# A change to a kernel

A Trainium2 kernel in raw Bass. Each change is traced through the code before it is run; then its result is given, and at the end why.

## The inputs

From the reference program:

~~~python
kernel_name = 'mk_pixart_resid_d4_seqx_r8_c10e00'
~~~

The reference program's inputs, by name, type and shape:

~~~text
x: float32 [64, 64, 128]
ctx_1024: float32 [64, 64, 128]
condB_tau: float32 [64]
fside_BxS2_0: float32 [64, 64]
condB_pt: float32 [64]
_lenS2: int32 [64]
L0_xcond_Wq: float32 [128, 128]
L0_xcond_bq: float32 [128]
L0_xcond_Wk: float32 [128, 128]
L0_xcond_bk: float32 [128]
L0_xcond_Wv: float32 [128, 128]
L0_xcond_bv: float32 [128]
L0_xcond_Wo: float32 [128, 128]
L0_xcond_bo: float32 [128]
L0_ffn_g_info: float32 [12, 2, 128]
L0_ffn_W_qkv: float32 [128, 384]
L0_ffn_W_proj: float32 [128, 128]
L0_ffn_b_proj: float32 [128]
L1_xcond_Wq: float32 [128, 128]
L1_xcond_bq: float32 [128]
L1_xcond_Wk: float32 [128, 128]
L1_xcond_bk: float32 [128]
L1_xcond_Wv: float32 [128, 128]
L1_xcond_bv: float32 [128]
L1_xcond_Wo: float32 [128, 128]
L1_xcond_bo: float32 [128]
L1_ffn_Wg: float32 [128, 8]
L1_ffn_We: float32 [128, 128]
L1_ffn_be: float32 [128]
L2_xcond_W_a: float32 [128, 128]
L2_xcond_W_c: float32 [128, 256]
L2_ffn_gate_w: float32 [128, 8]
L2_ffn_sh_gate: float32 [128, 256]
L2_ffn_sh_up: float32 [128, 256]
L2_ffn_sh_down: float32 [256, 128]
L2_ffn_rt_gate: float32 [8, 128, 256]
L2_ffn_rt_up: float32 [8, 128, 256]
L2_ffn_rt_down: float32 [8, 256, 128]
L3_xcond_Wq: float32 [128, 128]
L3_xcond_bq: float32 [128]
L3_xcond_Wk: float32 [128, 128]
L3_xcond_bk: float32 [128]
L3_xcond_Wv: float32 [128, 128]
L3_xcond_bv: float32 [128]
L3_xcond_Wo: float32 [128, 128]
L3_xcond_bo: float32 [128]
L3_ffn_Wr: float32 [8, 128]
L3_ffn_br: float32 [8]
L3_ffn_W1: float32 [8, 512, 128]
L3_ffn_b1: float32 [8, 512]
L3_ffn_W2: float32 [8, 128, 512]
L3_ffn_b2: float32 [8, 128]
~~~

## The kernel

This version passes the check below. Parts that the changes do not touch are left out, as marked.

~~~python
from contextlib import ExitStack
import numpy as np
import concourse.bass as bass
from concourse import mybir
from concourse.alu_op_type import AluOpType as ALU
ACT = mybir.ActivationFunctionType
AX = mybir.AxisListType
F32 = mybir.dt.float32
BF16 = mybir.dt.bfloat16
I32 = mybir.dt.int32
U32 = mybir.dt.uint32
B, S, D = 64, 64, 128
H, E = 16, 8
G = H // 2
TOK = B * S
TILES = TOK // 128
CHUNK = 512
# ... lines 18 to 22 left out
NE = 8
CAP = TOK // NE
WINDOW, DEV_POW = 16.0, 128.0
BIG = float(2 ** 60)
SLOTS = -(-(TOK // 128 + 8 - 1) // 4) * 4
TWO_ONES = float(np.array([0x3F803F80], np.uint32).view(np.float32)[0])
UNIT = 4
UNITS = B // UNIT
RG = 4
# ... lines 32 to 38 stand in the diff
for _n, _w in CST:
    CST_AT[_n] = CST_COLS
    CST_COLS += _w
def constants():
    p = np.arange(128)
# ... lines 44 to 46 left out
    parts = {
        "ident": np.eye(128),
        "v_mask": key_copy[:, None] == lane_copy[None, 0:16],
        "add_left": (add_row < 6) & (add_row // 3 == add_col),
        "head4": head[:, None] % HPR == np.arange(HPR)[None, :],
        "heads_pad": np.concatenate([np.zeros((128, 16)), head[:, None] == np.arange(H)[None, :], np.zeros((128, 16))], axis=1),
        "heads_rep": head[:, None] == p[None, :] % H,
        "mean_h": (p[:, None] // H == np.arange(CHUNKS)[None, :]) * (-0.5 / H),
        "first_w": NE - np.arange(NE)[None, :] + 0 * p[:, None],
# ... lines 56 to 63 stand in the diff
        "slot_no": np.arange(SLOTS)[None, :] + 0 * p[:, None],
        "row_no": 128 * (SLOTS + np.arange(TILES))[None, :] + p[:, None],
        "spare_row": 128 * np.arange(SLOTS)[None, :] + p[:, None],
    }
    return np.concatenate([parts[n] for n, _ in CST], axis=1).astype(np.float32)
def wait_reuse(eng, semaphore, value):
    if not isinstance(value, int) or value > 0:
        eng.wait_ge(semaphore, value)
def pipeline(eng, count, period, lag, step):
    first = -(-max(lag + 1, period) // period)
    for k in range(first * period):
        step(k, k // period, k % period, lambda l, k=k: k - l >= 0)
    with eng.Fori(first, count // period) as turn:
# ... lines 77 to 83 left out
def build(nc, a, out):
    ctx = ExitStack()
    with ctx:
        def sb(name, shape, dt=F32):
            return ctx.enter_context(nc.sbuf_tensor(name, shape, dt))
# ... lines 89 to 92 left out
        X = sb("X", [128, TILES, D])
        ctxT = sb("ctxT", [128, TOK])
        QT = sb("QT", [128, TILES * (D + 2)])
        ROW = [D + 2, D + 1]
# ... lines 97 to 102 left out
        def const(name, rows=128):
            return cst[0:rows, CST_AT[name]:CST_AT[name] + dict(CST)[name]]
        ident = const("ident")
        v_mask = const("v_mask")
        head4 = const("head4")
        heads_pad = const("heads_pad")
        heads_rep = const("heads_rep")
        mean_h = const("mean_h")
        first_w = const("first_w")
# ... lines 112 to 119 stand in the diff
        slot_no = const("slot_no")
        row_no = const("row_no")
        spare_row = const("spare_row")
        gcol = sb("gcol", [128, 2])
# ... lines 124 to 127 left out
        REG_ROWS = HPR * REG
# ... lines 129 to 150 left out
        rt = sb("rt", [128, 4, NE, TILES])
# ... lines 152 to 157 left out
        logit = sb("logit", [128, NE, TILES])
        oh = sb("oh", [128, NE, TILES])
# ... lines 160 to 165 left out
        xl = [work[1][:, 2 * CHUNK + TPC * (D + 2) * i:2 * CHUNK + TPC * (D + 2) * (i + 1)] for i in range(2)]
# ... lines 167 to 172 left out
        gate = sb("gate", [128, 4, TILES])
        guide_pad = gate[:, :, :].rearrange("p j t -> p (j t)")[:, 0:3 * H]
        ones128 = sb("ones128", [128, 128])
# ... lines 176 to 189 left out
        rw = sb("rw", [128, 2, NE])
        rb = sb("rb", [128, NE])
# ... lines 192 to 197 left out
        slot_row = sb("slot_row", [128, SLOTS], I32)
# ... lines 199 to 203 left out
        by_row = lambda x, m: x[:, 0:TPC * ROW[m]].rearrange("p (t d) -> p t d", d=ROW[m])
# ... lines 205 to 211 left out
        XS_ROWS = NE * TOK + (SLOTS - TILES) * 128
        xs_dram = [nc.dram_tensor(f"xs_dram{m}", [XS_ROWS, ROW[m]], F32).ap() for m in range(2)]
        ys_dram = nc.dram_tensor("ys_dram", [SLOTS * 128 + TOK, D], F32).ap()
        ps_sc = pb("ps_sc", RG)
        ps_pt = pb("ps_pt", 2)
        psT = pb("psT", 1)
# ... lines 218 to 220 left out
        last_xT = [ctxT[:, 2560 + 512 * i:3072 + 512 * i] for i in range(3)]
        psS = [ps_sc[:, 512 * i:512 * i + 512] for i in range(2)]
        psP = [ps_sc[:, 1024 + 512 * i:1536 + 512 * i] for i in range(2)]
        psO = [ps_pt[:, 512 * i:512 * i + 512] for i in range(2)]
# ... lines 225 to 275 left out
        route_pe = sem("route_pe")
        logit_half = sem("logit_half")
        logit_ready = sem("logit_ready")
# ... lines 279 to 309 left out
        group_step = sem("group_step")
        group_scan = sem("group_scan")
        group_rank = sem("group_rank")
        placed = sem("placed")
        counted = sem("counted")
# ... lines 315 to 320 stand in the diff
        group_norm = sem("group_norm")
        row_norm = sem("row_norm")
        row_norm_v = sem("row_norm_v")
        pair_turned = sem("pair_turned")
        pair_xT = sem("pair_xT")
        pair_logits = sem("pair_logits")
        logits_kept = sem("logits_kept")
        experts_loaded = sem("experts_loaded")
        tiles_loaded = [sem(f"tiles_loaded{i}") for i in range(2)]
# ... lines 330 to 348 left out
        e_y = sem("e_y")
        b2_loaded = sem("b2_loaded")
        ones_again = sem("ones_again")
# ... lines 352 to 361 stand in the diff
        g_loaded = sem("g_loaded")
        sim_step = sem("sim_step")
        sim_pe = sem("sim_pe")
# ... lines 365 to 388 left out
        SHARED_LN = [2, 3, 4, 5, 6]
        MOE = [(5, 256, SLOTS, 0), (7, 512, SLOTS, SLOTS)]
# ... lines 391 to 396 left out
        def _(sp):
            sp.dma_start(ctxT[:, 0:1024], a["ctxT"][:, 0:1024]).then_inc(ctx_first, 16)
            sp.dma_start(cst[:, :], a["cst"]).then_inc(cst_loaded, 16)
            sp.dma_start(tau_b[:, :], a["condB_tau"].rearrange("(o b) -> o b", o=1).broadcast_to([128, B])).then_inc(side_loaded, 16)
# ... lines 401 to 408 left out
            sp.dma_start(bo[:, :, :].rearrange("p l d -> p (l d)"), a["bo"].broadcast_to([128, 4 * D])).then_inc(w_loaded, 16)
            for l in range(1, 4):
                sp.dma_start(W[l][:, :, :], a["W"][l].rearrange("j d e -> d j e")).then_inc(w_loaded, 16)
            for q in range(4):
                sp.dma_start(X[:, 8 * q:8 * q + 8, :], xv[:, 8 * q:8 * q + 8, :]).then_inc(x_loaded, 16)
            sp.dma_start(w1f[:, 0:NE], a["L1_ffn_Wg"]).then_inc(w1f_loaded, 16)
            sp.dma_start(w1f[:, NE:NE + D], a["L1_ffn_We"]).then_inc(w1f_loaded, 16)
            sp.dma_start(be[:, :], a["L1_ffn_be"].broadcast_to([128, D])).then_inc(w1f_loaded, 16)
# ... lines 417 to 419 left out
            for h in range(2):
                sp.dma_start(gcols[64 * h:64 * h + 64, 0, :], a["pt2"][h:h + 1, :].broadcast_to([64, TILES])).then_inc(l2_loaded, 16)
            sp.dma_start(rw[:, 0, :], a["L2_ffn_gate_w"]).then_inc(mw_loaded, 16)
            sp.dma_start(rw[:, 1, :], a["L3_ffn_WrT"]).then_inc(mw_loaded, 16)
            sp.dma_start(rb[:, :], a["L3_ffn_br"].broadcast_to([128, NE])).then_inc(mw_loaded, 16)
            def zero_rows(m):
# ... lines 426 to 428 left out
                sp.dma_start(xs_dram[m].rearrange("(t p r) d -> p t (r d)", p=128, r=2),
                             zeros.unsqueeze(1).broadcast_to([128, n, 2 * ROW[m]])).then_inc(zeroed, 16)
            wmaskb_by_tile = [wmaskb[32 * j:32 * j + 32, :] for j in range(2)]
            sp.wait_ge(delta_split, 5)
            for r in range(RG):
                for h in range(2):
                    for j in range(3):
                        at = 32 * r + 3 * h + j
# ... lines 437 to 456 left out
            def mixture(m):
                ln, F, tiles, before = MOE[m]
# ... lines 459 to 473 left out
                else:
# ... lines 475 to 479 left out
                    for e in range(NE):
                        at = NE * n + 512 * e
                        sp.wait_ge(pv_ready, units_before[3] + -(-(at + 512) // vb_unit))
                        sp.dma_start(wv[:, at:at + 512].rearrange("p (j d) -> p j d", j=4),
                                     a["L3_ffn_W2T"][e].rearrange("(j p) d -> p j d", p=128)).then_inc(experts_loaded, 16)
                    sp.wait_ge(staged, 2 * units_before[4])
                    sp.dma_start(b2_all, a["L3_ffn_b2"].broadcast_to([128, NE * D])).then_inc(b2_loaded, 16)
                sp.wait_ge(place_step, PLACE_STEPS[m + 1])
                rows = [sp.alloc_register(f"row{m}{i}") for i in range(4)]
# ... lines 489 to 502 stand in the diff
                for q in range(4):
                    sp.dma_start(QT[:, 0:TOK].rearrange("p (t d) -> p t d", d=D)[:, 8 * q:8 * q + 8, :],
                                 ys_rows[:, 8 * q:8 * q + 8, :]).then_inc(rows_back[q], 16)
# ... lines 506 to 508 left out
            for q in range(4):
                sp.wait_ge(x_updated, TILES * 7 + 8 * q + 8)
                sp.dma_start(ov[:, 8 * q:8 * q + 8, :], X[:, 8 * q:8 * q + 8, :]).then_inc(stored, 16)
            sp.wait_ge(stored, 64)
        @block.gpsimd
        def _(pool):
            pool.memset(ones128[:, :], 1.0).then_inc(consts_ready, 1)
# ... lines 516 to 518 left out
            pool.tensor_copy(add_l[:, :], const("add_left")).then_inc(consts_ready, 1)
            pool.wait_ge(half_ready, 1)
            for i in range(2):
                rows = slice(64 * i, 64 * i + 64)
                pool.wait_ge(consts_ready, 2 + 2 * i)
                pool.memset(v_groups[rows, :, 1 - i, :], 0.0).then_inc(consts_ready, 1)
                pool.memset(v_groups[rows, :, i, E], 1.0).then_inc(consts_ready, 1)
            pool.wait_ge(consts_ready, 6)
            def attention(l):
                wb = units_before[l]
                pool.wait_ge(w_loaded, W_DMAS * 16)
                def stage(u):
# ... lines 531 to 533 left out
                    for h in range(2):
                        at = (u * UNIT + 2 * h) * S
                        pool.tensor_tensor(
                            by_head[:, 2 * h:2 * h + 2, :, :],
                            KT[:, at:at + 2 * S].rearrange("p (b k) -> p b k", k=S).unsqueeze(2).broadcast_to([128, 2, HPR, S]),
                            head4.unsqueeze(1).unsqueeze(3).broadcast_to([128, 2, HPR, S]), ALU.mult).then_inc(staged, 1)
                def add_bias(u):
                    t = 2 * u
                    pool.tensor_tensor(X[:, t:t + 2, :], X[:, t:t + 2, :], bo[:, l, :].unsqueeze(1).broadcast_to([128, 2, D]),
# ... lines 543 to 548 left out
                add_bias(1)
                for u in range(2, UNITS):
                    stage(u)
# ... lines 552 to 561 stand in the diff
                        pool.wait_ge(scored, q + 1)
# ... lines 563 to 573 stand in the diff
                    pool.wait_ge(q_ready, CHUNKS + c + 1)
                    q = QT[:, CHUNK * c:CHUNK * c + CHUNK]
                    pool.tensor_tensor(sq[c], q, q, ALU.mult).then_inc(squared, 1)
# ... lines 577 to 583 left out
                pool.partition_all_reduce(ext[:, 2:4], ext[:, 0:2], CHUNKS, bass.bass_isa.ReduceOp.max).then_inc(sim_pool, 2)
# ... lines 585 to 610 left out
            def mixture(m):
                ln, F, tiles, before = MOE[m]
                if m == 0:
                    pool.wait_ge(x_updated, TILES * 4)
# ... lines 615 to 622 stand in the diff
                    pool.wait_ge(e_y, before + k + 1)
                    pool.sem_inc(slot_free, 1)
                    pool.indirect_dma_start(ys_dram[:, :], bass.IndirectOffsetOnAxis(to_row[u // 4][:, u % 4:u % 4 + 1], 0),
                                            ys[u // 4][:, 128 * (u % 4):128 * (u % 4) + 128], None).then_inc(rows_out[u // 4], 16)
                pipeline(pool, tiles, 8, 0, put_back)
# ... lines 628 to 630 left out
            for i in range(2):
                rows = slice(64 * i, 64 * i + 64)
                if i == 1:
                    pool.wait_ge(ones_again, 2)
                pool.memset(v_groups[rows, :, 1 - i, :], 0.0).then_inc(ones_again, 1)
                pool.memset(v_groups[rows, :, i, E], 1.0).then_inc(ones_again, 1)
# ... lines 637 to 640 left out
        def _(v):
# ... lines 642 to 645 left out
            def split3(x, parts, counter, n):
                v.tensor_copy(parts[:, 0, :], x[:, 1, :]).then_inc(counter, 1)
                v.wait_ge(counter, n + 1)
                v.tensor_tensor(x[:, 2, :], x[:, 1, :], parts[:, 0, :], ALU.subtract).then_inc(counter, 1)
# ... lines 650 to 652 left out
                v.tensor_tensor(x[:, 1, :], x[:, 2, :], parts[:, 1, :], ALU.subtract).then_inc(counter, 1)
# ... lines 654 to 657 left out
            def windows():
# ... lines 659 to 665 left out
                v.tensor_scalar(wmask[:, 0, :], idx_row[0:64, :], winb[:, 2:3], -BIG, ALU.is_lt, ALU.mult).then_inc(win_step, 1)
                v.wait_ge(win_step, 5)
                v.tensor_scalar(wmask[:, 1, :], idx_row[0:64, :], winb[:, 3:4], -BIG, ALU.is_gt, ALU.mult).then_inc(win_step, 1)
                v.wait_ge(win_step, 6)
                v.tensor_tensor(wmaskb[:, :], wmask[:, 0, :], wmask[:, 1, :], ALU.min).then_inc(win_step, 1)
                v.tensor_scalar(gcols[:, 1, :], gcols[:, 0, :], idx_col, None, ALU.subtract).then_inc(gcol_step, 1)
# ... lines 672 to 677 left out
            def tile_stats(ln, t):
# ... lines 679 to 682 left out
                v.bn_stats(stats[:, bass.ds(t, 1), :].rearrange("p o c -> p (o c)"),
                           X[:, bass.ds(t, 1), :].rearrange("p o d -> p (o d)")).then_inc(stats_ready, 1)
# ... lines 685 to 705 left out
            def newton(ts, counter, n, done, j):
# ... lines 707 to 713 left out
                v.scalar_tensor_tensor(nmr[:, ts], lnw[:, 0, ts], -0.5, rstd[:, ts], ALU.mult, ALU.mult).then_inc(done, 1)
            def normalise_half(ln, k, u):
# ... lines 716 to 718 left out
                for j in range(TPC // 2, TPC):
                    t = k * TPC + j
                    v.tensor_scalar(xn[u][:, j, :], X[:, bass.ds(t, 1), :].rearrange("p o d -> p (o d)"),
                                    rstd[:, bass.ds(t, 1)], nmr[:, bass.ds(t, 1)], ALU.mult, ALU.add).then_inc(xn_half, 1)
            def take_values(l, c, slot):
                v.wait_ge(v_proj, CHUNKS * l + c + 1)
                v.tensor_copy(v_groups[0:64, bass.ds(c * CHUNKS * G, CHUNKS * G), 0, 0:E],
                              psO[slot][0:64, :].rearrange("p (g d) -> p g d", d=E)).then_inc(v_ready, 1)
# ... lines 727 to 735 left out
            def prepare(l, ln, tau):
                def step(k, turn, u, live):
                    if live(0):
                        normalise_half(ln, k, u)
                    if live(1):
                        s = (u + 1) % 2
                        v.wait_ge(xt_in_psum, CHUNKS * ln + k)
                        v.tensor_copy(xts[s][:, :], (psT, psY)[s][:, :]).then_inc(xt_ready, 1)
# ... lines 744 to 755 left out
            def attention(l):
                wb = units_before[l]
                masked = l == 1
                def scores(u):
# ... lines 760 to 763 left out
                    for t in range(2):
                        v.tensor_reduce(mx4[:, :, HPR * t:HPR * t + HPR], sc[:, :, HPR * t:HPR * t + HPR], AX.X,
# ... lines 766 to 771 left out
                    for t in range(2):
                        g = slice(HPR * t, HPR * t + HPR)
                        v.wait_ge(max_ready, 2 * n + t + 1)
                        v.tensor_tensor(pr[:, t], sc[:, :, g], mx4[:, :, g].unsqueeze(3).broadcast_to([128, RG, HPR, S]),
                                        ALU.subtract).then_inc(shifted, 1)
                def values(u):
# ... lines 778 to 787 stand in the diff
                    v.tensor_tensor(o_rows[:, :].rearrange("p (g d) -> p g d", d=E), o[:, :, 0:E],
                                    rden[:, :].unsqueeze(2).broadcast_to([128, 2 * H, E]), ALU.mult).then_inc(ots_ready, 1)
                def mix_registers(u):
# ... lines 791 to 808 left out
                for u in range(UNITS + 3):
                    if u < UNITS:
# ... lines 811 to 813 left out
                    elif l == 0 and u == UNITS:
                        windows()
                        guides()
                    elif masked and u < UNITS + 2:
                        mix_registers(u - 2)
                    if l == 3 and u == UNITS:
# ... lines 820 to 885 stand in the diff
                v.wait_ge(group_norm, 16)
# ... lines 887 to 896 stand in the diff
                v.wait_ge(zeroed, 32)
                def rows(k):
                    for t in range(k * TPC + TPC // 2, k * TPC + TPC):
                        v.tensor_scalar(rows_of_x[0][:, t, 0:D], X[:, t, :], rstd[:, t:t + 1], nmr[:, t:t + 1],
                                        ALU.mult, ALU.add).then_inc(xn_half, 1)
                v.wait_ge(norm_ready, 2 * 5 + 2)
                rows(0)
                rows(1)
                for k in range(2 * GROUPS + 2):
# ... lines 906 to 912 stand in the diff
                        v.wait_ge(score_act, q + 1)
                        ts = slice(8 * q, 8 * q + 8)
                        v.tensor_scalar(rows_of_x[0][:, ts, D + 1], gate[:, 2, ts], 0.5, 0.5, ALU.mult, ALU.add).then_inc(scored, 1)
                        place(0, q)
                    if k + 2 < CHUNKS:
                        rows(k + 2)
# ... lines 919 to 922 left out
            def shared_hidden(c):
                for j in range(2):
# ... lines 925 to 927 left out
                    v.tensor_tensor(sh_h[c % 2][j][:, :], sc2[j][:, :], psP[j][:, :], ALU.mult).then_inc(sh_hid, 1)
            def shared_add(c):
                v.wait_ge(sh_out, c + 1)
                xc = X[:, c * TPC:c * TPC + TPC, :].rearrange("p t d -> p (t d)")
                v.tensor_tensor(xc, psO[0][:, :], xc, ALU.add).then_inc(sh_added, 1)
            def classes():
# ... lines 934 to 951 left out
                v.tensor_reduce(ext[:, 0:1], sim, AX.XY, ALU.max).then_inc(sim_step, 1)
                v.tensor_reduce(ext[:, 1:2], sim, AX.XY, ALU.min, negate=True).then_inc(sim_step, 1)
# ... lines 954 to 956 left out
                v.tensor_scalar(simr, psT[0:CHUNKS, :], ext[:, 3:4], ext[:, 4:5], ALU.add, ALU.is_gt).then_inc(sim_step, 1)
# ... lines 958 to 964 left out
                v.tensor_tensor(clsb[:, 5, :], clsb[:, 1, :], clsb[:, 0, :], ALU.subtract).then_inc(neg_ready, 1)
# ... lines 966 to 1024 left out
            def routing():
                n = 0
                by_tile = lambda x: x.rearrange("p e t -> p t e")
# ... lines 1028 to 1046 left out
                flat = lambda j: rt[:, j, :, :].rearrange("p e t -> p (e t)")
# ... lines 1048 to 1119 left out
            def mixture(m):
                ln, F, tiles, before = MOE[m]
# ... lines 1122 to 1221 left out
        def _(act):
# ... lines 1223 to 1228 left out
            def normalise(ln, k, u):
                wait_reuse(act, xt_in_psum, CHUNKS * ln + k - 1)
                tiles = TPC // 2 if ln in SHARED_LN else TPC
# ... lines 1232 to 1258 left out
            def attention(l):
# ... lines 1260 to 1277 left out
                def four_roots(j):
                    ts = slice(4 * j, 4 * j + 4)
# ... lines 1280 to 1410 left out
            def mixture(m):
                ln, F, tiles, before = MOE[m]
                def rows(k):
# ... lines 1414 to 1478 left out
        def _(pe):
            pe.wait_ge(w0_loaded, 32)
            as_bf16 = cst[:, 0:256].bitcast(BF16)
            def keep_clock(bank, n):
                for _ in range(n):
                    pe.matmul(bank, as_bf16[:, 0:128], as_bf16, start=True, stop=True)
# ... lines 1485 to 1523 left out
            def attention(l):
# ... lines 1525 to 1534 left out
                def scores(u):
# ... lines 1536 to 1538 left out
                    for r in range(RG):
                        rows = slice(32 * r, 32 * r + (3 if masked else 6))
# ... lines 1541 to 1550 left out
                    for t in range(2):
                        for b in range(2):
                            at = (UNIT * u + 2 * t + b) * S
                            for r in range(RG):
                                rows = slice(32 * r, 32 * r + 32)
# ... lines 1556 to 1559 left out
                def turn(u, c):
# ... lines 1561 to 1563 left out
                    for r in range(RG):
                        at = 1024 * (c // 2) + 256 * r + 128 * (c % 2)
# ... lines 1566 to 1568 left out
                def values(u, c):
# ... lines 1570 to 1574 left out
                    for r in range(RG):
                        g = 2 * r + j
                        for b in range(2):
                            at = 512 * c + 128 * r + 64 * b
# ... lines 1579 to 1601 left out
                def turn_pair(p):
                    pe.wait_ge(row_norm, 2 * p + 2)
                    for t in range(2):
# ... lines 1605 to 1614 stand in the diff
                    if u < UNITS:
                        scores(u)
                    if u == 0:
                        if masked:
                            pe.wait_ge(reg_masked, REG_STEPS)
                        keep_clock(psO[1], 18)
                    if u == UNITS:
                        pe.wait_ge(shifted, 2 * (wb + UNITS))
                    if u >= UNITS:
                        keep_clock(psS[0], 5)
# ... lines 1625 to 1628 left out
                    if 1 <= u <= UNITS:
                        turn(u - 1, 0)
                        turn(u - 1, 1)
                        values(u - 1, 0)
                        turn(u - 1, 2)
                    if u >= 2:
# ... lines 1635 to 1642 stand in the diff
                        values(u - 1, 2)
                        values(u - 1, 3)
                if l == 3:
                    last_groups()
                elif l == 0:
                    keep_clock(psS[0], 18)
                elif l == 2:
                    pe.wait_ge(l2_loaded, 80)
                    keep_clock(psS[0], 4)
# ... lines 1652 to 1658 stand in the diff
                mm.then_inc(pair_turned, 1)
# ... lines 1660 to 1701 stand in the diff
                wait_reuse(pe, xt_ready, CHUNKS * ln + k - 1)
                for j in range(TPC):
                    mm = pe.transpose((psT, psY)[u][:, 128 * j:128 * j + 128], xn[u][:, j, :], ident)
                mm.then_inc(xt_in_psum, 1)
            def ranks():
                pe.wait_ge(route_step, 5)
                cols = oh[:, :, :].rearrange("p e t -> p (e t)")
                pe.matmul(psO[0][:, 0:256], ones128[:, :], cols, start=True, stop=True).then_inc(rank_ready, 1)
                pe.matmul(psO[1][:, 0:256], upto, cols, start=True, stop=True).then_inc(rank_ready, 1)
            def project_a(c):
                wait_reuse(pe, a_ready, c - 1)
                pe.matmul(psP[c % 2][:, :], wa[:, 0, :], ctxT[:, c * CHUNK:c * CHUNK + CHUNK], start=True, stop=True).then_inc(a_in_psum, 1)
            def mix_ctx(c):
                pe.wait_ge(a_ready, CHUNKS)
                wait_reuse(pe, z_ready, c - 1)
                for t in range(TPC * c, TPC * c + TPC):
                    at = 128 * (t % TPC)
# ... lines 1719 to 1777 left out
            def mixture(m):
                ln, F, tiles, before = MOE[m]
# ... lines 1780 to 1788 left out
                def logits(c):
                    pe.wait_ge(xt_ready, CHUNKS * ln + c + 1)
                    if c % 2 == 0 and c > 0:
                        pe.wait_ge(logit_ready, c // 2)
                        pe.wait_ge(group_step, GROUP_STEPS * (c // 2 - 1) + 6)
                    for j in range(TPC):
                        at = 32 * (c % 2) + NE * j
# ... lines 1796 to 1798 left out
                def shared_in(c):
                    for j in range(2):
                        for half, ps, made, free in ((0, psS, sh_gate, sh_act), (1, psP, sh_up, sh_hid)):
                            wait_reuse(pe, free, 2 * c + j - 1)
                            at = NE * 512 + 256 * half + 128 * j
                            pe.matmul(ps[j][:, :], wv[:, at:at + 128], KT[:, c * CHUNK:c * CHUNK + CHUNK],
                                      start=True, stop=True).then_inc(made, 1)
                def shared_down(c):
                    pe.wait_ge(sh_hid, 2 * c + 2)
                    wait_reuse(pe, sh_added, c)
                    for t in range(TPC):
                        for j in range(2):
                            at = (NE + 1) * 512 + 128 * j
# ... lines 1812 to 1814 left out
                if m == 0:
# ... lines 1816 to 1829 left out
                    pe.wait_ge(placed, GROUPS)
                    count(0, psO[1][:, 128:128 + NE])
                    for c in range(GROUPS, CHUNKS + 1):
                        if c < CHUNKS:
                            shared_in(c)
                        if c > GROUPS:
                            shared_down(c - 1)
# ... lines 1837 to 1845 stand in the diff
                pe.wait_ge(place_step, PLACE_STEPS[m + 1])
                w_out_at = (NE + 1) * 512 + 256 if m == 0 else NE * IN_COLS[1]
                experts = [pe.alloc_register(f"expert{m}{i}") for i in range(4)]
                expert_in = lambda i: pe.snap(experts[i], min_val=0, max_val=NE - 1)
                def expert_step(k, turn, u, live):
                    s = u % 2
                    if live(0):
                        if m == 0:
                            pe.wait_ge(e_scaled, k + 1)
                        elif u % 4 == 0:
                            pe.wait_ge(tiles_loaded[u // 4], 64 * (tiles // 8) * m + 64 * (turn + 1))
                        wait_reuse(pe, e_xT, before + k - 1)
                        pe.transpose((psT, psY)[s][:, 0:128], by_row(xl[u // 4], m)[:, u % 4, 0:D], ident).then_inc(e_turned, 1)
# ... lines 1859 to 1878 left out
            def classes():
# ... lines 1880 to 1898 left out
                pe.matmul(psT[0:CHUNKS, :], mean_h, n2[4][:, :], start=True, stop=True).then_inc(sim_pe, 1)
                for c in range(5, CHUNKS):
                    own(c)
            def registers():
# ... lines 1903 to 1907 left out
                def step(k, turn, u, live):
                    s, r = u, (u + 1) % 2
                    if live(0):
# ... lines 1911 to 1913 left out
                        for b in range(4):
                            at = k * 4 * S + S * b
                            for g in range(RG):
                                rows = slice(32 * g, 32 * g + 32)
# ... lines 1918 to 1931 left out
                    if live(2):
# ... lines 1933 to 1935 left out
                        by_group = Pt[s][:, 0:4 * RG * REG_ROWS].rearrange("p (b g q) -> p g b q", b=4, g=RG)
# ... lines 1937 to 2018 left out
~~~

## The check

Each version is built for the chip and then run in the instruction-level simulator with its race detector on. The run must end, and the outputs must be finite and agree with the reference within bounds. A version can fail by a data race, a semaphore race, a deadlock, NaN or inf, wrong values, a read of memory that it has not written, or a refusal by the build. The simulator fills memory that was never written with NaN and refuses most reads of bytes that still belong to an earlier tile.

## Change 1, to the kernel above

~~~diff
--- before.py
+++ after.py
@@ -32,7 +32,8 @@
 HPR = H // RG
 CST = [("ident", 128), ("v_mask", 16), ("add_left", 128), ("head4", HPR), ("heads_pad", 48),
        ("heads_rep", 128), ("mean_h", 8), ("first_w", NE), ("not_first", 256), ("upto", 128), ("below", 128),
-       ("not_first8", 64), ("region", 64), ("idx_row", 64),
+       ("not_first8", 64), ("not_first12", 96), ("not_first4", 32), ("region8", 64), ("region12", 96), ("region4", 32),
+       ("idx_row", 64),
        ("idx_col", 1), ("half_f", 128), ("slot_no", SLOTS), ("row_no", TILES), ("spare_row", SLOTS)]
 CST_AT = {}
 CST_COLS = 0
@@ -56,8 +57,8 @@
         "not_first": np.tile(np.arange(TILES) > 0, NE)[None, :] + 0 * p[:, None],
         "upto": p[:, None] <= p[None, :],
         "below": -1.0 * (p[:, None] > p[None, :]),
-        "not_first8": np.tile(np.arange(8) > 0, NE)[None, :] + 0 * p[:, None],
-        "region": (p[:, None] == 0) * (np.repeat(np.arange(NE) * TOK, 8)[None, :] - 1.0),
+        **{f"not_first{n}": np.tile(np.arange(n) > 0, NE)[None, :] + 0 * p[:, None] for n in (8, 12, 4)},
+        **{f"region{n}": (p[:, None] == 0) * (np.repeat(np.arange(NE) * TOK, n)[None, :] - 1.0) for n in (8, 12, 4)},
         "idx_row": np.arange(S)[None, :] + 0 * p[:, None],
         "idx_col": p[:, None] % S,
         "half_f": p[None, :] // S == p[:, None],
@@ -112,8 +113,8 @@
         not_first = const("not_first")
         upto = const("upto")
         below = const("below")
-        not_first8 = const("not_first8")
-        region = const("region")
+        not_first_of = {n: const(f"not_first{n}") for n in (8, 12, 4)}
+        region = {n: const(f"region{n}") for n in (8, 12, 4)}
         idx_row = const("idx_row")
         idx_col = const("idx_col")
         half_f = const("half_f", 2)
@@ -315,6 +316,7 @@
         score_act = sem("score_act")
         scattered = sem("scattered")
         nearly_out = sem("nearly_out")
+        mark = sb("mark", [128, 1])
         chain_step = sem("chain_step")
         group_root = sem("group_root")
         group_log = sem("group_log")
@@ -352,10 +354,18 @@
         PLACE_STEPS = [0, 12, 24]
         GROUPS = CHUNKS // 2
         GROUP_STEPS = 7
-        by_group = lambda x: x.rearrange("p (q e t) -> p q e t", q=GROUPS, e=NE)
+        GROUP_TILES = [[(8 * q, 8) for q in range(GROUPS)], [(0, 8), (8, 12), (20, 4), (24, 4), (28, 4)]]
         one_row = lambda x: x.rearrange("p e t -> p (e t)")
-        ROUTE = [[by_group(one_row(x)) for x in (logit[:, :, :], oh[:, :, :], rt[:, 0], rt[:, 1], rt[:, 2], rt[:, 3])],
-                 [by_group(x) for x in (logit3, oh3, *rt3)]]
+        ROUTE = [[one_row(x) for x in (logit[:, :, :], oh[:, :, :], rt[:, 0], rt[:, 1], rt[:, 2], rt[:, 3])],
+                 [logit3, oh3, *rt3]]
+        def flat_part(m, j, q):
+            first, n = GROUP_TILES[m][q]
+            return ROUTE[m][j][:, NE * first:NE * (first + n)]
+        def part(m, j, q):
+            return flat_part(m, j, q).rearrange("p (e t) -> p e t", e=NE)
+        LOGIT_AT = {t: 288 + NE * (t - (24 if q == 4 else first)) for q, (first, n) in enumerate(GROUP_TILES[1]) for t in range(first, first + n)}
+        rank_at = lambda q: psT[:, 384:384 + NE * GROUP_TILES[1][q][1]]
+        KEEP_AT, BEST_AT, RANK_AT = {8: 0, 14: 1, 16: 2}, {9: 0, 15: 1, 17: 2}, {10: 0, 16: 1}
         PAIR_AT, PAIRS = 5, 13
         CHAIN_STEPS = 7
         gauss_ready = sem("gauss_ready")
@@ -489,14 +499,15 @@
                 for j in range(4):
                     sp.reg_load(rows[j], slot_row[0:1, j:j + 1])
                 sp.wait_ge(scattered, 16 * TILES * (m + 1))
-                for k in range(tiles):
-                    g, j = k // 4, k % 4
-                    if j == 0 and g >= 2:
+                for g in range(tiles // 4):
+                    if g > 0:
+                        for j in range(4):
+                            sp.reg_load(rows[j], slot_row[0:1, 4 * g + j:4 * g + j + 1])
+                    at = [sp.snap(rows[j], min_val=0, max_val=XS_ROWS - 128) for j in range(4)]
+                    if g >= 2:
                         sp.wait_ge(e_xT, before + 4 * g - 4)
-                    if g > 0:
-                        sp.reg_load(rows[j], slot_row[0:1, k:k + 1])
-                    at = sp.snap(rows[j], min_val=0, max_val=XS_ROWS - 128)
-                    sp.dma_start(by_row(xl[g % 2], m)[:, j, :], xs_dram[m][bass.ds(at, 128), :]).then_inc(tiles_loaded[g % 2], 16)
+                    for j in range(4):
+                        sp.dma_start(by_row(xl[g % 2], m)[:, j, :], xs_dram[m][bass.ds(at[j], 128), :]).then_inc(tiles_loaded[g % 2], 16)
                 for i in range(2):
                     sp.wait_ge(rows_out[i], 16 * (tiles // 2) * (m + 1))
                 ys_rows = ys_dram[SLOTS * 128:, :].rearrange("(t p) d -> p t d", p=128)
@@ -552,10 +563,9 @@
                     add_bias(u)
                     if l == 3 and u in (12, 13, 14):
                         scatter(1, 0, 3 * (u - 12), min(3 * (u - 12) + 3, 8))
-                    if l == 3 and u == UNITS - 1:
-                        scatter(1, 1, 0, 8)
             def scatter(m, q, first, last):
-                ts = slice(8 * q, 8 * q + 8)
+                at, n = GROUP_TILES[m][q]
+                ts = slice(at, at + n)
                 if first == 0:
                     pool.wait_ge(placed, GROUPS * m + q + 1)
                     if m == 0:
@@ -563,11 +573,11 @@
                     else:
                         pool.tensor_copy(rows_of_x[1][:, ts, D], row_no[:, ts]).then_inc(numbered, 1)
                         pool.wait_ge(numbered, q + 2)
-                for t in range(8 * q + first, 8 * q + last):
+                for t in range(at + first, at + last):
                     pool.indirect_dma_start(xs_dram[m][:, :], bass.IndirectOffsetOnAxis(dest[:, t:t + 1], 0),
                                             rows_of_x[m][:, t, :], None).then_inc(scattered, 16)
                     if m == 1 and t == TILES - 3:
-                        pool.sem_inc(nearly_out, 1)
+                        pool.memset(mark[:, :], 0.0).then_inc(nearly_out, 1)
             pool.tensor_copy(ident8[:, :], ident[0:CHUNKS, 0:CHUNKS]).then_inc(consts_ready, 1)
             def classes():
                 for c in range(CHUNKS):
@@ -615,8 +625,8 @@
                     pool.tensor_copy(rows_of_x[0][:, :, D], row_no).then_inc(numbered, 1)
                     pool.wait_ge(numbered, 1)
                     pool.wait_ge(zeroed, 32)
-                for q in range(0 if m == 0 else 2, GROUPS):
-                    scatter(m, q, 0, 8)
+                for q in range(m, len(GROUP_TILES[m])):
+                    scatter(m, q, 0, GROUP_TILES[m][q][1])
                 def put_back(k, turn, u, live):
                     if u % 4 == 0:
                         pool.wait_ge(row_nos, before // 4 + 2 * turn + u // 4 + 1)
@@ -778,10 +788,10 @@
                     n = wb + u
                     o = psT[:, 0:288].rearrange("p (g d) -> p g d", d=E + 1)
                     v.wait_ge(pv_ready, n + 1)
-                    if l == 3 and u in (7, 11, 15):
-                        keep_logits((u - 7) // 4, psT[:, 288:352])
-                    if l == 3 and u in (9, 13):
-                        rank_of(1, (u - 9) // 4, psT[:, 352:416])
+                    if l == 3 and u + 1 in KEEP_AT:
+                        keep_logits(KEEP_AT[u + 1])
+                    if l == 3 and u + 1 in RANK_AT:
+                        rank_of(1, RANK_AT[u + 1], rank_at(RANK_AT[u + 1]))
                     v.reciprocal(rden[:, :], o[:, :, E]).then_inc(rden_ready, 1)
                     v.wait_ge(rden_ready, n + 1)
                     wait_reuse(v, o_turned, n)
@@ -820,66 +830,67 @@
                         four_variances(6)
                     if l == 3 and u in (4, 6, 8, 10, 12, 14, 16):
                         four_norms((u - 4) // 2)
-                    if l == 3 and u in (9, 13, 17):
-                        best_of(1, (u - 9) // 4)
+                    if l == 3 and u in BEST_AT:
+                        best_of(1, BEST_AT[u])
                     if 1 <= u <= UNITS:
                         values(u - 1)
                     if 2 <= u <= UNITS + 1:
                         update(u - 2)
-                    if l == 3 and u in (10, 14):
-                        place(1, (u - 10) // 4)
+                    if l == 3 and u in RANK_AT:
+                        place(1, RANK_AT[u])
                     behind = 2 if l == 3 else 3
                     if behind <= u < UNITS + behind:
                         for t in (2 * (u - behind), 2 * (u - behind) + 1):
                             tile_stats(UPD_OF[l] + 1, t)
                     if l == 3 and u == UNITS + 1:
                         four_variances(7)
-                        rank_of(1, 2, psT[:, 352:416])
+                        rank_of(1, 2, rank_at(2))
+                        place(1, 2)
                         four_norms(7)
-                        place(1, 2)
             def four_variances(j):
                 v.wait_ge(stats_ready, TILES * 7 + 4 * j + 4)
                 variance(slice(4 * j, 4 * j + 4), chain_step, CHAIN_STEPS * j)
             def four_norms(j):
                 v.wait_ge(group_root, j + 1)
                 newton(slice(4 * j, 4 * j + 4), chain_step, CHAIN_STEPS * j + 5, group_norm, 2 * j + 1)
-            def keep_logits(q, ps):
-                v.wait_ge(pair_logits, 4 * q + 4)
-                v.tensor_tensor(ROUTE[1][0][:, q], ps.rearrange("p (t e) -> p e t", e=NE),
-                                rb[:, :].unsqueeze(2).broadcast_to([128, NE, 8]), ALU.add).then_inc(logits_kept, 1)
+            def keep_logits(q):
+                first, n = GROUP_TILES[1][q]
+                at = LOGIT_AT[first]
+                v.wait_ge(pair_logits, (first + n) // 2)
+                v.tensor_tensor(part(1, 0, q), psT[:, at:at + NE * n].rearrange("p (t e) -> p e t", e=NE),
+                                rb[:, :].unsqueeze(2).broadcast_to([128, NE, n]), ALU.add).then_inc(logits_kept, 1)
             def best_of(m, q):
-                lg, one, diff, eq, scan, _ = ROUTE[m]
+                lg, one, diff, eq = [part(m, j, q) for j in range(4)]
+                first, size = GROUP_TILES[m][q]
                 n = GROUP_STEPS * (GROUPS * m + q)
-                ts = slice(8 * q, 8 * q + 8)
-                by_tile = lambda x: x[:, q].rearrange("p e t -> p t e")
-                over = lambda j: gate[:, j, ts].unsqueeze(1).broadcast_to([128, NE, 8])
+                ts = slice(first, first + size)
+                by_tile = lambda x: x.rearrange("p e t -> p t e")
+                over = lambda j: gate[:, j, ts].unsqueeze(1).broadcast_to([128, NE, size])
                 if m == 0:
                     v.wait_ge(logit_ready, q + 1)
                 else:
                     v.wait_ge(logits_kept, q + 1)
                 v.tensor_reduce(gate[:, 0, ts], by_tile(lg), AX.X, ALU.max).then_inc(group_step, 1)
                 v.wait_ge(group_step, n + 1)
-                v.tensor_tensor(diff[:, q], lg[:, q], over(0), ALU.subtract).then_inc(group_step, 1)
+                v.tensor_tensor(diff, lg, over(0), ALU.subtract).then_inc(group_step, 1)
                 v.wait_ge(group_step, n + 2)
-                v.scalar_tensor_tensor(eq[:, q], diff[:, q], 0.0, first_w.unsqueeze(2).broadcast_to([128, NE, 8]),
+                v.scalar_tensor_tensor(eq, diff, 0.0, first_w.unsqueeze(2).broadcast_to([128, NE, size]),
                                        ALU.is_equal, ALU.mult).then_inc(group_step, 1)
                 v.wait_ge(group_step, n + 3)
                 v.tensor_reduce(gate[:, 1, ts], by_tile(eq), AX.X, ALU.max).then_inc(group_step, 1)
                 v.wait_ge(group_step, n + 4)
-                v.tensor_tensor(one[:, q], eq[:, q], over(1), ALU.is_equal).then_inc(group_step, 1)
+                v.tensor_tensor(one, eq, over(1), ALU.is_equal).then_inc(group_step, 1)
                 v.wait_ge(group_step, n + 5)
-                flat = lambda x: x[:, q].rearrange("p e t -> p (e t)")
-                v.tensor_tensor_scan(flat(scan), not_first8, flat(one), 0.0, ALU.mult, ALU.add).then_inc(group_scan, 1)
+                v.tensor_tensor_scan(flat_part(m, 4, q), not_first_of[size], flat_part(m, 1, q), 0.0, ALU.mult, ALU.add).then_inc(group_scan, 1)
             def rank_of(m, q, ps):
-                _, one, _, _, _, at = ROUTE[m]
                 v.wait_ge(group_rank, GROUPS * m + q + 1)
-                v.tensor_tensor(at[:, q], ps.rearrange("p (e t) -> p e t", e=NE), one[:, q], ALU.mult).then_inc(group_step, 1)
+                v.tensor_tensor(part(m, 5, q), ps.rearrange("p (e t) -> p e t", e=NE), part(m, 1, q), ALU.mult).then_inc(group_step, 1)
             def place(m, q):
-                at = ROUTE[m][5]
                 n = GROUP_STEPS * (GROUPS * m + q)
-                ts = slice(8 * q, 8 * q + 8)
+                first, size = GROUP_TILES[m][q]
+                ts = slice(first, first + size)
                 v.wait_ge(group_step, n + 6)
-                v.tensor_reduce(gate[:, 1, ts], at[:, q].rearrange("p e t -> p t e"), AX.X, ALU.add).then_inc(group_step, 1)
+                v.tensor_reduce(gate[:, 1, ts], part(m, 5, q).rearrange("p e t -> p t e"), AX.X, ALU.add).then_inc(group_step, 1)
                 v.wait_ge(group_step, n + 7)
                 v.tensor_copy(dest[:, ts], gate[:, 1, ts]).then_inc(placed, 1)
             def last_groups():
@@ -887,10 +898,11 @@
                 for t in range(30, TILES):
                     v.tensor_scalar(rows_of_x[1][:, t, 0:D], X[:, t, :], rstd[:, t:t + 1], nmr[:, t:t + 1],
                                     ALU.mult, ALU.add).then_inc(row_norm_v, 1)
-                keep_logits(3, psT[:, 288:352])
-                best_of(1, 3)
-                rank_of(1, 3, psT[:, 352:416])
-                place(1, 3)
+                for q in (3, 4):
+                    keep_logits(q)
+                    best_of(1, q)
+                    rank_of(1, q, rank_at(q))
+                    place(1, q)
             def dispatch():
                 norms(5)
                 v.wait_ge(mw_loaded, 48)
@@ -906,7 +918,7 @@
                     q = (k - 2) // 2
                     if k % 2 == 0 and q >= 0:
                         v.wait_ge(route_pe, CHUNKS + 2 * q + 2)
-                        v.tensor_copy(ROUTE[0][0][:, q], psO[1][:, 0:64].rearrange("p (t e) -> p e t", e=NE)).then_inc(logit_ready, 1)
+                        v.tensor_copy(part(0, 0, q), psO[1][:, 0:64].rearrange("p (t e) -> p e t", e=NE)).then_inc(logit_ready, 1)
                         best_of(0, q)
                     elif q >= 0:
                         rank_of(0, q, psO[1][:, 64:128])
@@ -1605,10 +1617,11 @@
                         mm = pe.transpose(psY[:, 128 * t:128 * t + 128], rows_of_x[1][:, 2 * p + t, 0:D], ident)
                     mm.then_inc(pair_turned, 1)
                 def route_pair(p):
-                    if p % 4 == 0:
-                        wait_reuse(pe, logits_kept, p // 4)
+                    for q, (first, n) in enumerate(GROUP_TILES[1]):
+                        if 2 * p == first:
+                            wait_reuse(pe, logits_kept, q)
                     for t in range(2):
-                        mm = pe.matmul(psT[:, 288 + NE * ((2 * p + t) % 8):288 + NE * ((2 * p + t) % 8) + NE],
+                        mm = pe.matmul(psT[:, LOGIT_AT[2 * p + t]:LOGIT_AT[2 * p + t] + NE],
                                        pair_and_o[p % 2][:, 128 * t:128 * t + 128], rw[:, 1, :], start=True, stop=True)
                     mm.then_inc(pair_logits, 1)
                 for u in range(UNITS + 2):
@@ -1635,8 +1648,8 @@
                         project(u - 2)
                     if l == 3 and u >= PAIR_AT:
                         route_pair(u - PAIR_AT)
-                    if l == 3 and u in (10, 14):
-                        rank(1, (u - 10) // 4, psT[:, 352:416])
+                    if l == 3 and u in RANK_AT:
+                        rank(1, RANK_AT[u], rank_at(RANK_AT[u]))
                     if 1 <= u <= UNITS:
                         values(u - 1, 1)
                         turn(u - 1, 3)
@@ -1652,7 +1665,7 @@
                     for c in range(4):
                         project_a(c)
             def last_groups():
-                rank(1, 2, psT[:, 352:416])
+                rank(1, 2, rank_at(2))
                 pe.wait_ge(row_norm, 2 * PAIRS + 2)
                 for t in range(2):
                     mm = pe.transpose(psS[0][:, 128 * t:128 * t + 128], rows_of_x[1][:, 2 * PAIRS + t, 0:D], ident)
@@ -1660,42 +1673,45 @@
                 pe.wait_ge(group_step, GROUP_STEPS * (GROUPS + 2) + 6)
                 pe.wait_ge(pair_xT, 1)
                 for t in range(2):
-                    mm = pe.matmul(psT[:, 288 + NE * (2 + t):296 + NE * (2 + t)], last_xT[0][:, 128 * t:128 * t + 128], rw[:, 1, :],
-                                   start=True, stop=True)
+                    at = LOGIT_AT[2 * PAIRS + t]
+                    mm = pe.matmul(psT[:, at:at + NE], last_xT[0][:, 128 * t:128 * t + 128], rw[:, 1, :], start=True, stop=True)
                 mm.then_inc(pair_logits, 1)
-                keep_clock(psP[1], 8)
+                keep_clock(psP[1], 2)
                 pe.wait_ge(row_norm, 30)
                 pe.wait_ge(row_norm_v, 2)
                 for t in range(TPC):
                     mm = pe.transpose(psS[1][:, 128 * t:128 * t + 128], rows_of_x[1][:, 28 + t, 0:D], ident)
                 mm.then_inc(pair_turned, 1)
+                rank(1, 3, rank_at(3))
                 pe.wait_ge(pair_xT, 2)
+                pe.wait_ge(group_step, GROUP_STEPS * (GROUPS + 3) + 6)
                 for t in range(TPC):
-                    mm = pe.matmul(psT[:, 320 + NE * t:328 + NE * t], last_xT[1][:, 128 * t:128 * t + 128],
+                    mm = pe.matmul(psT[:, LOGIT_AT[28 + t]:LOGIT_AT[28 + t] + NE], last_xT[1][:, 128 * t:128 * t + 128],
                                    rw[:, 1, :], start=True, stop=True)
                 mm.then_inc(pair_logits, 2)
-                rank(1, 3, psT[:, 352:416])
+                rank(1, 4, rank_at(4))
                 count(1, psS[0][:, 0:NE])
-            so_far = lambda m, q: ROUTE[m][4][:, q, :, 7:8]
+            so_far = lambda m, q: part(m, 4, q)[:, :, GROUP_TILES[m][q][1] - 1:GROUP_TILES[m][q][1]]
             def rank(m, q, at):
-                _, one, _, _, scan, _ = ROUTE[m]
-                flat = lambda x: x[:, q].rearrange("p e t -> p (e t)")
-                pe.wait_ge(group_scan, GROUPS * m + q + 1)
+                n = GROUP_TILES[m][q][1]
                 if m == 0:
                     wait_reuse(pe, placed, q - 1)
                 else:
                     wait_reuse(pe, placed, GROUPS + q)
                     wait_reuse(pe, logits_kept, q + 1)
-                pe.matmul(at, below, flat(one), start=True, stop=False)
-                pe.matmul(at, ones128[:, :], flat(scan), start=False, stop=False)
+                pe.matmul(at, ones128[:, :], region[n], start=True, stop=False)
+                wait_reuse(pe, group_scan, GROUPS * m + q)
                 for p in range(q):
-                    pe.matmul(at.rearrange("p (e t) -> p e t", e=NE), ones128[:, :], so_far(m, p).broadcast_to([128, NE, 8]),
+                    pe.matmul(at.rearrange("p (e t) -> p e t", e=NE), ones128[:, :], so_far(m, p).broadcast_to([128, NE, n]),
                               start=False, stop=False)
-                pe.matmul(at, ones128[:, :], region, start=False, stop=True).then_inc(group_rank, 1)
+                pe.wait_ge(group_scan, GROUPS * m + q + 1)
+                pe.matmul(at, below, flat_part(m, 1, q), start=False, stop=False)
+                pe.matmul(at, ones128[:, :], flat_part(m, 4, q), start=False, stop=True).then_inc(group_rank, 1)
             def count(m, at):
-                for q in range(GROUPS):
+                groups = len(GROUP_TILES[m])
+                for q in range(groups):
                     mm = pe.matmul(at, ones128[:, :], so_far(m, q).rearrange("p e t -> p (e t)"),
-                                   start=(q == 0), stop=(q == GROUPS - 1))
+                                   start=(q == 0), stop=(q == groups - 1))
                 mm.then_inc(counted, 1)
             def turn_x(ln, k, u):
                 normalised(ln, k)
@@ -1837,9 +1853,9 @@
                 else:
                     pe.wait_ge(experts_loaded, 16 * (5 + 2 * NE))
                 if m == 1:
-                    pe.wait_ge(placed, GROUPS * 2)
+                    pe.wait_ge(placed, GROUPS + len(GROUP_TILES[1]))
                     pe.wait_ge(nearly_out, 1)
-                    keep_clock(psP[1], 28)
+                    keep_clock(psP[1], 26)
                 if m == 0:
                     pe.wait_ge(sh_added, CHUNKS)
                     pe.wait_ge(down_loaded, 16)
~~~

### Trace

1. The diff, in order.
- CST/constants/consts: `not_first8` (64) and `region` (64) become three widths each, 64+96+32 columns per family.
- `mark`: new [128,1] SBUF tensor.
- `GROUP_TILES`, `flat_part`, `part`, `LOGIT_AT`, `rank_at`, `KEEP_AT`, `BEST_AT`, `RANK_AT`: layer-3 groups become 8, 12, 4, 4, 4 tiles.
- sync: four `reg_load`/`snap` per g, then four DMAs.
- pool: `scatter(1, 1)` leaves attention; `nearly_out` comes from a memset; mixture scatters from q=m.
- vector: keep/best/rank/place take group sizes; `four_norms(7)` follows `place(1, 2)`; `last_groups` does q=3,4.
- tensor: `route_pair`, `last_groups`, `rank` (region matmul first, `group_scan` waits later), `count`, `keep_clock` lengths, `placed` total.

2. Constants. `parts` gains `not_first{n}` and `region{n}` for 8, 12, 4, with widths 8n = 64, 96, 32, equal to CST. Growth is 384-128 = 256 fp32 columns, 1 KiB per partition, plus `mark`. The SBUF total cannot be formed, since most allocations are left out. `region[n]` is [128, 8n]; row 0 holds e*TOK-1 and `ones128` spreads it to all partitions. As matmul and scan operands these are SBUF fp32, as before.

3. Layout. Flat 256 columns: groups start at 0, 64, 160, 192, 224 and end at 256, with no overlap. `part` gives [128, 8, n]. `so_far` takes column n-1: 7, 11, 3, 3, 3. For m=0 all starts are 64q, the old layout. The layer-3 logit layout previously had the same 256 flat columns, so the new slices stay inside.

4. PSUM columns in psT (512 fp32, one bank). `o` is 0:288. LOGIT_AT: q0 288..351, q1 288..383, q2 288..319, q3 288..319, q4 320..351. `rank_at` is 384..447, 384..479, 384..415. Nothing printed overlaps during attention.

5. Pair counts. `route_pair(p)` runs at u=p+5. Keep q0 at u=8 wants `pair_logits` 4, and p=3 has run. q1 at u=14 wants 10, and p=9 gives 10. q2 at u=16 wants 12, and p=11 gives 12. u=17 gives 13, pair 13 gives 14 (q3 wants 14), and `mm.then_inc(pair_logits, 2)` gives 16 (q4 wants 16). No wait exceeds its supply.

6. Reuse of logits columns. `if 2 * p == first` fires at p=4 (`logits_kept` 1), p=10 (2) and p=12 (3). Does p=12 overwrite q2 early? Keep q2 is vector's u=16, the third increment; tensor's p=12 is u=17 and waits for it. Does it meet the later reads of `o` in that bank? `project(15)` precedes `route_pair(12)` and consumes what those reads make; its waits are left out but unchanged.

7. Step counts. best 5, rank 1, place 1 = 7. Vector order: best q0 u=9, rank/place q0 u=10, best q1 u=15, rank/place q1 u=16, best/rank/place q2 u=17, then q3 and q4. n = 28, 35, 42, 49, 56. Each base is the previous total, so waits n+1..n+7 each meet one increment. `keep_logits` uses its own counter. `group_rank` reaches 5..9 and `placed` 9, matching `GROUPS + len(GROUP_TILES[1])`.

8. Deadlock at u=16? Vector's `values(15)` waits `pv_ready`, then keep q2 and `rank_of(1, 1)`. Tensor at u=16 issues `route_pair(11)`, then `rank(1, 1)`, which needs `placed` 5 (u=10), `logits_kept` 2 (u=14) and `group_scan` 6 (best at u=15). All come earlier on vector. At u=10, `rank(1, 0)` needs `logits_kept` 1 and `group_scan` 5, from u=8 and u=9.

9. Tail. Tensor `rank(1, 2)` waits `placed` 6, `logits_kept` 3, `group_scan` 7; vector supplies them with place q1, keep q2 and best q2. Does moving `four_norms(7)` behind `place(1, 2)` close a cycle? The rank needs no tile 28..31, and route pair 12 uses tiles 24,25 normalised by `four_norms(6)` at u=16. Next `group_step` 48 is `rank_of(1, 2)`. `rank(1, 3)` needs `placed` 7 and `logits_kept` 4, and vector gets `pair_logits` 14 before it. Then `group_step` 55 is `rank_of(1, 3)`, after which the q4 logits are written. `rank(1, 4)` needs `placed` 8, `logits_kept` 5, `group_scan` 9. The chain advances.

10. Bank sharing in the tail. The Trainium skill's PSUM page makes a collision by bank and quadrant, even for disjoint columns. Pair 13's logits follow `group_step` 48, so the vector read of rank q2 has finished. `rank(1, 3)` starts after `logits_kept` 4; vector then runs SBUF-only `best_of`. The q4 logits follow step 55; `place` reads SBUF and `keep_logits(4)` waits for 16. `rank(1, 4)` starts after `logits_kept` 5. Each handover is closed by a counter attached to the reader.

11. The moved `group_scan` wait. The first matmul into `at` now waits only on `placed`/`logits_kept`. For m=1, `placed` GROUPS+q places it after `place(1, q-1)`. At q=1 and q=0 vector may still be in another unit; `project(u - 2)` before it consumes the last `o`. The accumulation stays consecutive on tensor: start=True on region, then so_far, below, scan with stop=True. No other matmul enters between, so bits are not cleared mid-sum. All terms are integers, so the new order gives the same sum.

12. For m=0 only `wait_reuse(pe, placed, q - 1)` precedes the region matmul into psO[1][:,64:128]. Can vector's `tensor_copy(part(0, 0, q), psO[1][:, 0:64]...)` still be reading that bank? Formerly `group_scan` q+1 excluded it. Rows 0 and 1 are made before the loop and `rows(k + 2)` inside it, so a transpose of chunk 2q+4 placed before `rank(0, q)` would order it; one of chunk 2q+3 would not. The call site (lines 1816 to 1829) is left out, so this stays open. `logits(2q+2)` waits step 7q+6, so the rank comes before it and that wait does not help. Bytes are disjoint; only bank overlap is in question.

13. so_far reads: `group_scan` GROUPS*m+q covers scans p<q, and q+1 covers `one` and the last scan. For `count`, the last rank waited on `group_scan` 9; five groups, start at 0, stop at 4.

14. Pool. Attention scatters q0 at u=12,13,14 as 3+3+2 = 8. Mixture m=1 covers q=1..4: 12+4+4+4 = 24, total 32, matching `16 * TILES * (m + 1)`. m=0 covers q=0..3. `numbered` is 1 from m=0, then q+2 each. t=29 lies in q4, so `nearly_out` fires once, from a write to private `mark`. No one reads `mark`.

15. Sync. Loads precede `snap`, which is redone each g; indices reach 39 with SLOTS=40. The `e_xT` guard for g>=2 still precedes the DMAs, and each slot set still gets four increments of 16.

16. Weighing. Counts, columns and waits of the new grouping agree throughout. The riskiest access is the early region matmul: for m=1 `logits_kept` q+1, `placed` and, in attention, `project(u - 2)` before it close it; for m=0 the deciding call site is unseen, leaving a real chance of a bank race. SBUF growth of about 1 KiB is a smaller risk. With no printed line reaching a failure, a pass is the forecast.

Verdict before the run: it passes the check (chance of passing: 64 in 100).

### Result

The version failed with a data race.

~~~text
PsumBankConflict: PSUM bank conflict (core 0): DVE READ(ps_pt) and the earlier PE WRITE(ps_pt) both use PSUM bank 5, partitions 0-31, and nothing orders them: the earlier instruction is PE instruction #5159 and engine DVE is only synchronized with PE instructions through #5154.
Prior Instruction I-15313 :  PE Matmult out=[dt.float32@ps_pt_set+576:[[1024, 128], [1, 64]]] in=[dt.float32@cst_set+1172:[[1669, 128], [1, 64]], dt.float32@ones128_set:[[128, 128], [1, 128]]] start_tensor_calc=True stop_tensor_calc=False tile_size=(128, 128) tile_position=(0, 0) 
Current Instruction I-4147 : DVE TensorCopy wait:S[route_pe]>=10 out=[dt.float32@logit_set:[[256, 128], [1, 64]]] in=[dt.float32@ps_pt_set+512:[[1024, 128], [1, 8], [8, 8]]]  update:S[logit_ready]++1
~~~

## Trying a fix

Step 12 found it. PE #5159, `start_tensor_calc=True` into ps_pt+576, is the `region[8]` matmul of `rank(0, 0)`. DVE's TensorCopy reads ps_pt+512 after `route_pe` 10. `placed` does not hold back that matmul; `logit_ready` q+1, attached to the reader, does, while `group_scan` can stay late.

~~~diff
--- before.py
+++ after.py
@@ -1697,4 +1697,5 @@
                 if m == 0:
                     wait_reuse(pe, placed, q - 1)
+                    pe.wait_ge(logit_ready, q + 1)
                 else:
                     wait_reuse(pe, placed, GROUPS + q)
~~~

The TensorCopy that reads the logits raises `logit_ready` to q+1, and `best_of(0, q)` already needs that count before it raises `group_scan`, so the wait adds no cycle. `place(0, q - 1)` precedes the copy on the vector engine, so the earlier rank has been read too. For m=1 the printed waits already order the psT readers. What remains is a fault in layer 3 that this early stop hid. Chance of passing: 83 in 100.

The patched version passed the check.

The run confirms that ordering the m=0 region matmul behind the logits copy is enough for the check; the patched version was not run on a chip. The patch cures the fault. It gives up only the start of `rank(0, q)` ahead of that copy: the region and `so_far` matmuls may still precede scan q. The forecast's "the printed waits already order the psT readers" rests, during attention, on left-out waits of `project`.

## Why change 1 failed

The rule is in the message and in the Trainium skill's PSUM page: TensorE writing while VectorE reads one bank × quadrant collides, even at disjoint columns. Before the change, `pe.wait_ge(group_scan, GROUPS * m + q + 1)` stood ahead of every matmul in `rank`, and the scan ends `best_of(0, q)`, which needs the copy's result. A chip could return wrong logits and status 1004 when the accesses overlap; not run.

The trace in hindsight. The forecast of a pass was wrong, and step 12 held the reason. It found the exact pair, named the lost guard ("Formerly `group_scan` q+1 excluded it") and then left it open because a transpose of chunk 2q+4 might order the two. Step 16 turned that into "no printed line reaching a failure".

The escape was testable. At q=3 the copy runs at k=8, and `if k + 2 < CHUNKS: rows(k + 2)` makes no chunk 10, so that ordering cannot exist for the last group. `placed` 2 there comes from `place(0, 1)`, which does not depend on copy 3. At q=0 the one m=0 wait still ahead of the region matmul is vacuous.

"Bytes are disjoint; only bank overlap is in question" also undersold the fault, since step 10 had itself stated that disjoint columns still collide. The layer-3 handovers in steps 10 and 11 use `logits_kept`, `group_step` and `placed`, and the patched version keeps them unchanged.

To carry over. When a matmul is hoisted above a semaphore wait, list every access by another engine, read or write, to the same PSUM bank and quadrant that the wait also excluded, for every branch and for the first and last group, where `wait_reuse` may be no wait. Here m=1 kept `logits_kept`, while m=0 had nothing for the logits copy.
